# Sharing the one-hot construction of the matrix build between VectorE and GpSimd, and moving the node-stage steps within the layer loops

A Trainium2 kernel in raw Bass, reviewed for correctness before it was run.

## The reference

~~~python
import numpy as np
import jax
import jax.numpy as jnp
def _softmax(x, axis=-1):
    return jax.nn.softmax(x, axis=axis)
def _gelu(x):
    return jax.nn.gelu(x, approximate=True)
def _silu(x):
    return jax.nn.silu(x)
def _sigmoid(x):
    return jax.nn.sigmoid(x)
def _layernorm(x, axis=-1, eps=1e-05):
    m = jnp.mean(x, axis=axis, keepdims=True)
    v = jnp.var(x, axis=axis, keepdims=True)
    return (x - m) / jnp.sqrt(v + eps)
def _scatter_add(tgt, idx, src, axis=0):
    return tgt.at[idx].add(src)
def _segment_sum(src, seg, n):
    return jax.ops.segment_sum(src, seg, n)
kernel_name = 'mk_gnn_preln_d2_gnn_r8_3f8e70'
def setup_inputs(seed: int=0):
    np.random.seed(seed)
    _w = jnp.asarray
    def _rec_inputs():
        import jax
        import jax.numpy as jnp
        _gk = jax.random.key(seed)
        x = -0.000202 + 1 * jax.random.normal(jax.random.fold_in(_gk, 1), (12500, 64), jnp.float32)
        _s = jax.random.randint(jax.random.fold_in(_gk, 2), (100000,), 0, 12500, jnp.int32)
        _d = jax.random.randint(jax.random.fold_in(_gk, 3), (100000,), 0, 12500, jnp.int32)
        _loop = jnp.arange(12500, dtype=jnp.int32)
        src = jnp.concatenate([_s, _d, _loop])
        dst = jnp.concatenate([_d, _s, _loop])
        _o = jnp.argsort(dst, stable=True)
        src = src[_o]
        dst = dst[_o]
        edge_attr_64 = -9.77346e-05 + 0.999888 * jax.random.normal(jax.random.fold_in(_gk, 11), (212500, 64), jnp.float32)
        return (x, src, dst, edge_attr_64)
    x, src, dst, edge_attr_64 = _rec_inputs()
    def _L0_gnn_setup():
        import jax, jax.numpy as jnp
        import numpy as np
        N_NODES = 12500
        N_EDGES = 200000
        D = 64
        N_LAYERS = 3
        def _sage_conv(x, src, dst, Wl, Wr, b, n_nodes):
            msgs = x[src]
            summed = jax.ops.segment_sum(msgs, dst, num_segments=n_nodes)
            cnt = jax.ops.segment_sum(jnp.ones(src.shape[0], x.dtype), dst, num_segments=n_nodes)
            agg = summed / jnp.maximum(cnt, 1.0)[:, None]
            return agg @ Wl + x @ Wr + b
        key = jax.random.key(seed)
        k1, k2, k3, k4 = jax.random.split(key, 4)
        x = jax.random.normal(k1, (N_NODES, D), dtype=jnp.float32)
        edge_index = jax.random.randint(k2, (2, N_EDGES), 0, N_NODES, dtype=jnp.int64)
        scale = 1.0 / np.sqrt(D)
        Wl = jax.random.normal(k3, (N_LAYERS, D, D), dtype=jnp.float32) * scale
        Wr = jax.random.normal(k4, (N_LAYERS, D, D), dtype=jnp.float32) * scale
        b = jnp.zeros((N_LAYERS, D), dtype=jnp.float32)
        return {'x': x, 'edge_index': edge_index, 'Wl': Wl, 'Wr': Wr, 'b': b}
    _L0_gnn_all = _L0_gnn_setup()
    _L0_gnn_in = {k: v for k, v in _L0_gnn_all.items() if k in ('Wl', 'Wr', 'b')}
    del _L0_gnn_all
    def _L1_gnn_setup():
        import jax, jax.numpy as jnp
        import numpy as np
        N_NODES = 6250
        N_EDGES = 100000
        H_DIM = 64
        def scatter_mean(e, receiver, num_segments):
            sums = jax.ops.segment_sum(e, receiver, num_segments=num_segments)
            counts = jax.ops.segment_sum(jnp.ones((e.shape[0],), e.dtype), receiver, num_segments=num_segments)
            return sums / jnp.maximum(counts, 1.0)[:, None]
        key = jax.random.key(seed)
        ks = jax.random.split(key, 10)
        h = H_DIM
        v = jax.random.normal(ks[0], (N_NODES, h), dtype=jnp.float32)
        e = jax.random.normal(ks[1], (N_EDGES, h), dtype=jnp.float32)
        edge_index = jax.random.randint(ks[2], (2, N_EDGES), 0, N_NODES, dtype=jnp.int64)
        def glorot(k, shape):
            fan_in, fan_out = shape
            lim = np.sqrt(6.0 / (fan_in + fan_out)).astype(np.float32)
            return jax.random.uniform(k, shape, jnp.float32, -lim, lim)
        W0 = glorot(ks[3], (2 * h, h))
        b0 = jnp.zeros((h,), jnp.float32)
        W1 = glorot(ks[4], (h, h))
        b1 = jnp.zeros((h,), jnp.float32)
        W2 = glorot(ks[5], (h, h))
        b2 = jnp.zeros((h,), jnp.float32)
        return {'v': v, 'edge_index': edge_index, 'e': e, 'W0': W0, 'b0': b0, 'W1': W1, 'b1': b1, 'W2': W2, 'b2': b2}
    _L1_gnn_all = _L1_gnn_setup()
    _L1_gnn_in = {k: v for k, v in _L1_gnn_all.items() if k in ('W0', 'b0', 'W1', 'b1', 'W2', 'b2')}
    del _L1_gnn_all
    return {'x': x, 'src': src, 'dst': dst, 'edge_attr_64': edge_attr_64, 'L0_gnn_Wl': _L0_gnn_in['Wl'], 'L0_gnn_Wr': _L0_gnn_in['Wr'], 'L0_gnn_b': _L0_gnn_in['b'], 'L1_gnn_W0': _L1_gnn_in['W0'], 'L1_gnn_b0': _L1_gnn_in['b0'], 'L1_gnn_W1': _L1_gnn_in['W1'], 'L1_gnn_b1': _L1_gnn_in['b1'], 'L1_gnn_W2': _L1_gnn_in['W2'], 'L1_gnn_b2': _L1_gnn_in['b2']}
def reference(x, src, dst, edge_attr_64, L0_gnn_Wl, L0_gnn_Wr, L0_gnn_b, L1_gnn_W0, L1_gnn_b0, L1_gnn_W1, L1_gnn_b1, L1_gnn_W2, L1_gnn_b2):
    import jax
    import jax.numpy as jnp
    def _L0_gnn_ref(x, edge_index, Wl, Wr, b):
        import jax, jax.numpy as jnp
        import numpy as np
        N_NODES = 12500
        N_EDGES = 200000
        D = 64
        N_LAYERS = 3
        def _sage_conv(x, src, dst, Wl, Wr, b, n_nodes):
            msgs = x[src]
            summed = jax.ops.segment_sum(msgs, dst, num_segments=n_nodes)
            cnt = jax.ops.segment_sum(jnp.ones(src.shape[0], x.dtype), dst, num_segments=n_nodes)
            agg = summed / jnp.maximum(cnt, 1.0)[:, None]
            return agg @ Wl + x @ Wr + b
        src, dst = (edge_index[0], edge_index[1])
        n = x.shape[0]
        h = x
        for i in range(N_LAYERS - 1):
            h = _sage_conv(h, src, dst, Wl[i], Wr[i], b[i], n)
            h = jax.nn.relu(h)
        h = _sage_conv(h, src, dst, Wl[-1], Wr[-1], b[-1], n)
        return h
    def _L1_gnn_ref(v, edge_index, e, W0, b0, W1, b1, W2, b2):
        import jax, jax.numpy as jnp
        import numpy as np
        N_NODES = 6250
        N_EDGES = 100000
        H_DIM = 64
        def scatter_mean(e, receiver, num_segments):
            sums = jax.ops.segment_sum(e, receiver, num_segments=num_segments)
            counts = jax.ops.segment_sum(jnp.ones((e.shape[0],), e.dtype), receiver, num_segments=num_segments)
            return sums / jnp.maximum(counts, 1.0)[:, None]
        receiver = edge_index[1]
        agg = scatter_mean(e, receiver, v.shape[0])
        x = jnp.concatenate([agg, v], axis=-1)
        x = jax.nn.relu(x @ W0 + b0)
        x = jax.nn.relu(x @ W1 + b1)
        x = x @ W2 + b2
        return x
    edge_index = jnp.stack([src, dst])
    h = jnp.maximum(_layernorm(x, axis=-1), 0.0)
    x = x + _L0_gnn_ref(h, edge_index, L0_gnn_Wl, L0_gnn_Wr, L0_gnn_b)
    h = jnp.maximum(_layernorm(x, axis=-1), 0.0)
    x = x + _L1_gnn_ref(h, edge_index, edge_attr_64, L1_gnn_W0, L1_gnn_b0, L1_gnn_W1, L1_gnn_b1, L1_gnn_W2, L1_gnn_b2)
    return x
_drawn_inputs = setup_inputs
def setup_inputs(seed=0):
    import zlib
    import numpy as np
    out = dict(_drawn_inputs(seed))
    spreads = {'L0_gnn_b': (0.0, 0.1),
     'L1_gnn_b0': (0.0, 0.1),
     'L1_gnn_b1': (0.0, 0.1),
     'L1_gnn_b2': (0.0, 0.1)}
    factors = {}
    for name, (base, spread) in spreads.items():
        noise = np.random.default_rng([zlib.crc32(name.encode()), seed]).standard_normal(out[name].shape)
        drawn = base * np.exp(spread * noise) if base else spread * noise
        out[name] = jnp.asarray(drawn.astype(out[name].dtype))
    for name, factor in factors.items():
        out[name] = (out[name] * factor).astype(out[name].dtype)
    return out
~~~

## The kernel before

This version passed the check below.

Parts that the change does not touch are left out, as marked.

~~~python
from contextlib import ExitStack
import concourse.bass as bass
from concourse import mybir
F32 = mybir.dt.float32
F16 = mybir.dt.float16
F8 = mybir.dt.float8e4
I32 = mybir.dt.int32
U8 = mybir.dt.uint8
ALU = mybir.AluOpType
ACT = mybir.ActivationFunctionType
AX = mybir.AxisListType
N = 12500
E = 212500
D = 64
LAYERS = 3
EPS = 1e-5
GP = 125
GT = N // GP
GE = E // GP
P = 128
LO = 125
HI = N // LO
G = 5
BLOCK = 500
NB = N // BLOCK
GROUPS = BLOCK // G
COLS = (HI + 1) * G
SUBS = BLOCK // LO
PAIR = 2
UNITS = GROUPS // PAIR
OH_SLOTS = 5
PS_SLOTS = 2
ROW = 425
ROWS = E // ROW
COUNT_BITS = 87.5
LOW_SCALE = 2048.0
MAX_H = 60000.0
CHUNKS = 5
CHUNK = HI // CHUNKS
SC = 4
SR = 17
NS = NB * SC
SPAN = 152
DMA_P = 112
assert LO * SR * NS == E and GROUPS * G * NB == N and ROW * ROWS == E
def dense_path(nc, x, src, dst, attr, Wl, Wr, b, W0, b0, W1, b1, W2, b2, out, verdict, used, kept):
    with ExitStack() as ctx:
        def sb(name, shape, dt=F32, stack=ctx):
            return stack.enter_context(nc.sbuf_tensor(name, shape, dt))
        def pb(name, shape, dt=F32, stack=ctx):
            return stack.enter_context(nc.psum_tensor(name, shape, dt))
        def sem(name, stack=ctx):
            used.append(stack.enter_context(nc.semaphore(name)))
            return used[-1]
        def pool_dma_sem(name):
            return kept.enter_context(nc.semaphore(name))
        matrix = nc.dram_tensor("matrix", (NB, P, HI * BLOCK), U8).ap()
        h_T = [nc.dram_tensor(f"h_T{i}", (D, N), F32).ap() for i in range(LAYERS)]
        rcnt_d = nc.dram_tensor("rcnt_d", (1, N), F32).ap()
        H = [sb(f"H{i}", [LO, HI, 2 * D], F16) for i in range(2)]
# ... lines 61 to 73 left out
        flags = sb("flags", [P, 4])
        ps_build = [pb(f"ps_build{i}", [P, PAIR, 512]) for i in range(PS_SLOTS)]
        ps_S = [pb(f"ps_S{i}", [P, 512]) for i in range(2)]
        ps_mix = pb("ps_mix", [P, 512])
        ps_turn = pb("ps_turn", [P, 512])
        constants = sem("constants")
        sp_turns, act_turns, pe_turns, pool_turns = sem("sp_turns"), sem("act_turns"), sem("pe_turns"), sem("pool_turns")
        def by_tile(a):
            return a.rearrange("(h p) d -> p h d", p=LO)
        with ExitStack() as part:
            def psb(name, shape, dt=F32):
                return sb("p_" + name, shape, dt, part)
            X = psb("X", [LO, HI, D])
            Y = psb("Y", [LO, HI, D])
# ... lines 88 to 181 left out
            def _(pe):
# ... lines 183 to 188 left out
                for t in range(NB):
                    if t >= 2:
                        pe.wait_ge(h_copied, t - 1)
                    for k in range(SUBS):
                        last = nc.tensor.transpose(ps_build[t % 2][0:D, 0, LO * k:LO * (k + 1)], Y[:, SUBS * t + k, :], ident[0:LO, 0:LO])
                    last.then_inc(h_turned, 1)
                pe.wait_ge(c_ok, 1)
                for t in range(NB):
# ... lines 197 to 313 left out
        def load_chunk(sp, l, t, c):
            at = slice(c * CHUNK * BLOCK, (c + 1) * CHUNK * BLOCK)
            sp.dma_start(A0[:, at].bitcast(U8), matrix[bass.ds(t, 1), :, at].rearrange("o p c -> (o p) c")).then_inc(chunk_in[l - 1][c], 16)
        def hold(eng, turns, sem_, value, *more):
            eng.wait_ge(sem_, value)
            for s_, v_ in more:
# ... lines 320 to 336 left out
        def node_pe_mix(pe, nd, l, j):
            hold(pe, pe_turns, nd.scaled[0], j + 1, (nd.scaled[1], j + 1), (nd.hT_in, 16 * j + 16))
            for k in range(SUBS):
                to, at = ps_mix[0:LO, D * k:D * (k + 1)], slice(LO * k, LO * (k + 1))
                nc.tensor.matmul(to, scaled[0][:, at], wl[:, l, :], start=True, stop=False)
                nc.tensor.matmul(to, scaled[1][:, at], wl[:, l, :], start=False, stop=False)
                last = nc.tensor.matmul(to, hT_in[:, at], wr[:, l, :], start=False, stop=True)
            last.then_inc(nd.mixed, 1)
        def node_pe_turn(pe, nd, j):
            hold(pe, pe_turns, nd.acted, j + 1)
            for k in range(SUBS):
                last = nc.tensor.transpose(ps_turn[0:D, LO * k:LO * (k + 1)], h_rows[:, k, :], ident[0:LO, 0:LO])
            last.then_inc(nd.turned, 1)
        def node_dve_scale(dve, nd, half, j):
            dve.wait_ge(nd.in_, 16 * j + 16)
# ... lines 352 to 367 left out
        def node_act_turn(act, nd, j):
            act.wait_ge(nd.turned, j + 1)
            act.wait_ge(nd.free, j + 1)
            nc.scalar.copy(hT_out[:, :], ps_turn[0:D, 0:BLOCK]).then_inc(nd.copied, 1)
        def node_pool(pool, nd, l, j):
            hold(pool, pool_turns, nd.high, j + 1)
            nc.gpsimd.tensor_scalar(big[:, :, :], halves[:, :, 0:D], LOW_SCALE, None, ALU.mult).then_inc(nd.big, 1)
            hold(pool, pool_turns, nd.low, j + 1)
            nc.gpsimd.tensor_copy(H[(l + 1) % 2][:, bass.ds(SUBS * j, SUBS), :], halves[:, :, :]).then_inc(nd.placed, 1)
        def node_sp_load(sp, nd, l, j, first=False):
            if not first:
                hold(sp, sp_turns, nd.scaled[0], j, (nd.scaled[1], j), (nd.mixed, j))
            sp.dma_start(rcb[:, :], rcnt_d[0:1, bass.ds(BLOCK * j, BLOCK)].broadcast_to((P, BLOCK))).then_inc(nd.in_, 16)
            sp.dma_start(hT_in[0:D, :], h_T[l][:, bass.ds(BLOCK * j, BLOCK)]).then_inc(nd.hT_in, 16)
        def node_sp_store(sp, nd, l, j):
            hold(sp, sp_turns, nd.copied, j + 1)
            sp.dma_start(h_T[l + 1][:, bass.ds(BLOCK * j, BLOCK)], hT_out[:, :]).then_inc(nd.stored, 16)
            hold(sp, nd.free, nd.stored, 16 * j + 16)
        with ExitStack() as part:
            iota_c = sb("iota_c", [P, 512], F16, part)
            onehot_c = sb("onehot_c", [P, OH_SLOTS, PAIR, COLS], F16, part)
            onehot_l = sb("onehot_l", [P, OH_SLOTS, PAIR, P], F16, part)
            rowmax = sb("rowmax", [P, NB], F32, part)
            colx = sb("colx", [P, 2, GROUPS], F32, part)
            def bs(name):
                return sem("b_" + name, part)
            iota_ok, onehots, built, evacuated, agged, rows_ok = (
                bs("iota_ok"), bs("onehots"), bs("built"), bs("evacuated"), bs("agged"), bs("rows_ok"))
            a_stored = [bs("a_stored0"), bs("a_stored1")]
            colx_ok = bs("colx_ok")
            nd = Node(0, part)
            A = [A0[:, :], A1]
            countrow = [a[:, HI * BLOCK:(HI + 1) * BLOCK].bitcast(U8) for a in A]
            block = part.enter_context(nc.Block())
            def turns(eng, body):
                body(0, 0)
                body(1, 1)
                with eng.Fori(1, (NB - 1) // 2) as m:
                    body(m * 2, 0)
                    body(m * 2 + 1, 1)
                for i in range(NB - 1, NB + 2):
                    body(i, i % 2)
            def does(i, lag):
                return 0 <= i - lag < NB if isinstance(i, int) else True
            @block.sync
            def _(sp):
                def body(i, par):
                    if does(i, 1):
                        hold(sp, sp_turns, evacuated, i * UNITS)
                        for c in range(CHUNKS):
                            at = slice(c * CHUNK * BLOCK, (c + 1) * CHUNK * BLOCK)
                            sp.dma_start(matrix[bass.ds(i - 1, 1), :, at].rearrange("o p c -> (o p) c"),
                                         A[1 - par][:, at].bitcast(U8)).then_inc(a_stored[1 - par], 16)
                        node_sp_load(sp, nd, 0, i - 1, first=isinstance(i, int) and i == 1)
                    if does(i, 2):
                        node_sp_store(sp, nd, 0, i - 2)
                turns(sp, body)
                sp.wait_ge(a_stored[0], 16 * CHUNKS * ((NB + 1) // 2))
                sp.wait_ge(a_stored[1], 16 * CHUNKS * (NB // 2))
                sp.wait_ge(nd.summed[1], NB)
                sp.wait_ge(rows_ok, NB)
                for c in range(CHUNKS):
                    load_chunk(sp, 1, 0, c)
                sp.wait_ge(nd.stored, 16 * NB)
            @block.gpsimd
            def _(pool):
                nc.gpsimd.iota(iota_c[:, :], pattern=[[1, 512]], base=0, channel_multiplier=0,
                               allow_small_or_imprecise_dtypes=True).then_inc(iota_ok, 1)
                nc.gpsimd.memset(onehot_c[:, :, :, BLOCK:BLOCK + 1], 1.0).then_inc(iota_ok, 1)
                nc.gpsimd.memset(onehot_c[:, :, :, BLOCK + 1:COLS], 0.0).then_inc(iota_ok, 1)
                pool.sem_inc(nd.free, 1)
                pool.sem_inc(nd.placed, 1)
                def body(i, par):
                    if does(i, 2):
                        node_pool(pool, nd, 0, i - 2)
                turns(pool, body)
            @block.tensor
            def _(pe):
                pe.wait_ge(iota_ok, 4)
                def body(i, par):
                    for k in range(UNITS):
                        if does(i, 0):
                            slot = k % OH_SLOTS
                            pe.wait_ge(onehots, i * UNITS + k + 1)
                            if not (isinstance(i, int) and i == 0 and k < PS_SLOTS):
                                pe.wait_ge(evacuated, i * UNITS + k + 1 - PS_SLOTS)
                            for g in range(PAIR):
                                last = nc.tensor.matmul(ps_build[k % PS_SLOTS][:, g, 0:COLS], onehot_l[:, slot, g, :],
                                                        onehot_c[:, slot, g, :], start=True, stop=True)
                            last.then_inc(built, 1)
                        if does(i, 1):
                            if k == 0:
                                more = [(nd.scaled[0], i - 1)] if not (isinstance(i, int) and i == 1) else []
                                hold(pe, pe_turns, evacuated, i * UNITS, *more)
                            if k == UNITS // 2 and not (isinstance(i, int) and i == 1):
                                hold(pe, pe_turns, nd.scaled[1], i - 1)
                            half = k // (UNITS // 2)
                            for q in range(2):
                                h = 2 * k + q
                                last = nc.tensor.matmul(ps_S[half][:, 0:BLOCK], H[0][:, h, :], A[1 - par][0:LO, h * BLOCK:(h + 1) * BLOCK],
                                                        start=h % (HI // 2) == 0, stop=h % (HI // 2) == HI // 2 - 1)
                            if k % (UNITS // 2) == UNITS // 2 - 1:
                                last.then_inc(nd.summed[half], 1)
                        if does(i, 2) and k == 8:
                            node_pe_mix(pe, nd, 0, i - 2)
                        if does(i, 2) and k == 18:
                            node_pe_turn(pe, nd, i - 2)
                turns(pe, body)
            @block.scalar
            def _(act):
                def body(i, par):
                    for k in range(UNITS):
                        if does(i, 0):
                            more = []
                            if k == 0 and not (isinstance(i, int) and i < 2):
                                more = [(nd.summed[1], i - 1)]
                                more.append((rows_ok, i - 1))
                                more.append((a_stored[par], (i - par) * (8 * CHUNKS)))
                            hold(act, act_turns, built, i * UNITS + k + 1, *more)
                            to = A[par].rearrange("p (h g f) -> p g h f", h=HI + 1, f=G)[:, PAIR * k:PAIR * (k + 1), :, :]
                            nc.scalar.activation(to, ps_build[k % PS_SLOTS][:, :, 0:COLS].rearrange("p g (h f) -> p g h f", f=G),
                                                 ACT.Copy, saturate=True).then_inc(evacuated, 1)
                        if does(i, 2) and k == 10:
                            node_act_relu(act, nd, i - 2)
                        if does(i, 2) and k == 22:
                            node_act_turn(act, nd, i - 2)
                turns(act, body)
            @block.vector
            def _(dve):
                nc.vector.memset(hT_in[D:D + 1, :], 1.0).then_inc(iota_ok, 1)
                dve.wait_ge(iota_ok, 4)
                def body(i, par):
                    if does(i, 0):
                        if not (isinstance(i, int) and i == 0):
                            dve.wait_ge(built, i * UNITS)
                        nc.vector.tensor_copy(colx[:, 0, :], col[:, bass.ds(i * GROUPS, GROUPS)])
                        nc.vector.tensor_copy(colx[:, 1, :], low[:, bass.ds(i * GROUPS, GROUPS)]).then_inc(colx_ok, 1)
                        dve.wait_ge(colx_ok, i + 1)
                    for k in range(UNITS):
                        if does(i, 0):
                            slot = k % OH_SLOTS
                            if not (isinstance(i, int) and i == 0 and k < OH_SLOTS):
                                dve.wait_ge(built, i * UNITS + k + 1 - OH_SLOTS)
                            for g in range(PAIR):
                                at = PAIR * k + g
                                nc.vector.tensor_scalar(onehot_c[:, slot, g, 0:BLOCK], iota_c[:, 0:BLOCK], colx[:, 0, at:at + 1], None, ALU.is_equal)
                                last = nc.vector.tensor_scalar(onehot_l[:, slot, g, :], iota_c[:, 0:P], colx[:, 1, at:at + 1], None, ALU.is_equal)
                            last.then_inc(onehots, 1)
                        if does(i, 1) and k == UNITS // 2 + 4:
                            node_dve_scale(dve, nd, 0, i - 1)
                        if does(i, 1) and k == 2:
                            dve.wait_ge(evacuated, i * UNITS)
                            nc.vector.tensor_reduce(rowmax[:, bass.ds(i - 1, 1)], countrow[1 - par], AX.X, ALU.max).then_inc(rows_ok, 1)
                        if does(i, 2) and k == 3:
                            node_dve_scale(dve, nd, 1, i - 2)
                        if does(i, 2) and k == 26:
                            node_dve_low(dve, nd, i - 2)
                turns(dve, body)
                dve.wait_ge(rows_ok, NB)
                nc.vector.tensor_reduce(flags[:, 2:3], rowmax[:, :], AX.X, ALU.max).then_inc(rows_ok, 1)
        def layer(l):
            last_layer = l == LAYERS - 1
            with ExitStack() as part:
                def ls(name):
                    return sem(f"l{l}_{name}", part)
# ... lines 533 to 536 left out
                consumed = [ls(f"consumed{c}") for c in range(CHUNKS - 1)] + [nd.summed[1]]
                if last_layer:
                    x_in = lsb("x_in", [LO, SUBS, D])
                    x1 = lsb("x1", [LO, SUBS, D])
# ... lines 541 to 552 left out
                    p0, y0_ok, p1, y1_ok, p2, x1b_ok, out_ok, out_stored, out_free, step = (
                        ls("p0"), ls("y0_ok"), ls("p1"), ls("y1_ok"), ls("p2"), ls("x1b_ok"), ls("out_ok"),
                        pool_dma_sem("l2_out_stored"), ls("out_free"), ls("step"))
                else:
                    iota_s = lsb("iota_s", [P, SPAN], F16)
                    edges = lsb("edges", [LO, 2, SR, D])
# ... lines 559 to 565 left out
                SE = A1S[:, :]
# ... lines 567 to 591 left out
                def _(pool):
# ... lines 593 to 600 left out
                    def body(t):
                        if multiplies(t):
                            if has_node(t):
                                more = [(aggd, t)] if last_layer else []
                                hold(pool, pool_turns, nd.scaled[0], t, (nd.scaled[1], t), (nd.mixed, t), *more)
                            pool.dma_start(rcb[:, :], rcnt_d[0:1, bass.ds(t * BLOCK, BLOCK)].broadcast_to((P, BLOCK))).then_inc(nd.in_, 16)
                            pool.dma_start(hT_in[0:D, :], h_T[l][:, bass.ds(t * BLOCK, BLOCK)]).then_inc(nd.hT_in, 16)
                            if last_layer:
                                if has_node(t):
                                    hold(pool, pool_turns, x1_ok, t)
                                pool.dma_start(x_in[:, :, :], x.rearrange(node_rows, k=SUBS, p=LO)[bass.ds(t, 1), :, :, :]
                                               .rearrange("o p k d -> (o p) k d")).then_inc(x_ok, 16)
                        if has_node(t) and not last_layer:
                            node_pool(pool, nd, l, t - 1)
                            hold(pool, pool_turns, nd.copied, t)
                            pool.dma_start(h_T[l + 1][:, bass.ds((t - 1) * BLOCK, BLOCK)], hT_out[:, :]).then_inc(nd.stored, 16)
                            hold(pool, nd.free, nd.stored, t * 16)
                        if has_node(t) and last_layer:
                            hold(pool, pool_turns, x1_ok, t)
                            nc.gpsimd.tensor_tensor(x1b[:, :, :], x1[:, :, :], b2_bc[:, :, :], ALU.add).then_inc(x1b_ok, 1)
                            hold(pool, pool_turns, out_ok, t)
                            pool.dma_start(out.rearrange(node_rows, k=SUBS, p=LO)[bass.ds(t - 1, 1), :, :, :]
                                           .rearrange("o p k d -> (o p) k d"), result[:, :, :]).then_inc(out_stored, 16)
                            hold(pool, out_free, out_stored, t * 16)
                    turns(pool, body)
                    if last_layer:
                        pool.wait_ge(out_stored, 16 * NB)
                    else:
                        pool.wait_ge(nd.stored, 16 * NB)
                def superchunk(pe, t, k):
                    slot = k % 2
                    waits = [(esplit, t * SC + k + 1)]
                    if not (isinstance(t, int) and t == 0 and k < 2):
                        waits.append((eadded, t * SC + k - 1))
                    hold(pe, pe_turns, hot, t * SC + k + 1, *waits)
                    for r in range(SR):
                        last = nc.tensor.matmul(ps_build[slot][:, 0, 0:SPAN], edge_halves[:, slot, r, :], onehot[:, slot, r, :],
                                                start=r == 0, stop=r == SR - 1)
                    last.then_inc(esummed, 1)
                @block.tensor
                def _(pe):
                    def body(t):
                        for h in range(HI):
                            half, c = h // (HI // 2), h // CHUNK
                            if multiplies(t):
                                if h % (HI // 2) == 0 and has_node(t):
                                    hold(pe, pe_turns, nd.scaled[half], t)
                                if h % CHUNK == 0:
                                    hold(pe, pe_turns, loaded[c], t * 16 + 16)
                                last = nc.tensor.matmul(ps_S[half][:, 0:BLOCK], H[l % 2][:, h, :], A0[0:LO, h * BLOCK:(h + 1) * BLOCK],
                                                        start=h % (HI // 2) == 0, stop=h % (HI // 2) == HI // 2 - 1)
                                if h % CHUNK == CHUNK - 1 and h < HI - 1:
                                    last.then_inc(consumed[c], 1)
                                if h % (HI // 2) == HI // 2 - 1:
                                    last.then_inc(nd.summed[half], 1)
                                if not last_layer and h % 25 == 20:
                                    superchunk(pe, t, h // 25)
                            if not has_node(t):
                                continue
                            j = t - 1
                            if h == 4:
                                node_pe_mix(pe, nd, l, j)
                            if h == 30 and not last_layer:
                                node_pe_turn(pe, nd, j)
                            if last_layer:
                                if h == 40:
                                    hold(pe, pe_turns, normed, t)
                                    for k in range(SUBS):
                                        last2 = nc.tensor.transpose(ps_turn[0:D, LO * k:LO * (k + 1)], xc[:, k, :], ident[0:LO, 0:LO])
                                    last2.then_inc(turned2, 1)
                                if h == 52:
                                    hold(pe, pe_turns, h2_ok, t, (aggd, t))
                                    nc.tensor.matmul(ps_build[0][0:D, 0, 0:BLOCK], w0a[:, :], agg[:, :], start=True, stop=False)
                                    nc.tensor.matmul(ps_build[0][0:D, 0, 0:BLOCK], w0v[:, :], h2T[:, :], start=False, stop=True).then_inc(p0, 1)
                                if h == 64:
                                    hold(pe, pe_turns, y0_ok, t)
                                    nc.tensor.matmul(ps_build[0][0:D, 1, 0:BLOCK], w1[:, :], y0[:, :], start=True, stop=True).then_inc(p1, 1)
                                if h == 76:
                                    hold(pe, pe_turns, y1_ok, t)
                                    for k in range(SUBS):
                                        last2 = nc.tensor.matmul(ps_build[1][0:LO, 0, D * k:D * (k + 1)], y1[:, LO * k:LO * (k + 1)], w2[:, :],
                                                                 start=True, stop=True)
                                    last2.then_inc(p2, 1)
                    turns(pe, body)
                @block.scalar
                def _(act):
# ... lines 687 to 690 left out
                    def body(t):
                        if multiplies(t) and not last_layer:
                            if not has_node(t):
                                fetch(t, 0)
                                fetch(t, 1)
                            for k in range(SC):
                                slot = k % 2
                                act.wait_ge(edges_in[slot], (t * (SC // 2) + k // 2 + 1) * 32)
                                if not (isinstance(t, int) and t == 0 and k < 2):
                                    act.wait_ge(esummed, t * SC + k - 1)
                                nc.scalar.activation(edge_halves[:, slot, :, 0:D], edges[:, slot, :, :], ACT.Copy).then_inc(ehigh, 1)
                                act.wait_ge(eresid, t * SC + k + 1)
                                nc.scalar.activation(edge_halves[:, slot, :, D:2 * D], edges[:, slot, :, :], ACT.Copy,
                                                     scale=LOW_SCALE).then_inc(esplit, 1)
                                act.wait_ge(esplit, t * SC + k + 1)
                                if k < 2:
                                    fetch(t, k + 2)
                                elif not is_last(t):
                                    fetch(t + 1, k - 2)
                                if has_node(t):
                                    if k == 1:
                                        node_act_relu(act, nd, t - 1)
                                    if k == 2:
                                        node_act_turn(act, nd, t - 1)
                        elif not last_layer:
                            node_act_relu(act, nd, t - 1)
                            node_act_turn(act, nd, t - 1)
                        if has_node(t) and last_layer:
                            act.wait_ge(centred, t)
                            nc.scalar.activation(sq[:, :, :], xc[:, :, :], ACT.Square).then_inc(squared, 1)
# ... lines 721 to 731 left out
                def _(dve):
                    def hots(t, k):
                        slot = k % 2
                        dve.wait_ge(edges_in[slot], (t * (SC // 2) + k // 2 + 1) * 32)
                        nc.vector.tensor_reduce(emax[:, bass.ds(t * SC + k, 1)], edges[:, slot, :, :], AX.XY, ALU.max,
                                                apply_absolute_value=True).then_inc(emaxed, 1)
                        dve.wait_ge(emaxed, t * SC + k + 1)
                        dve.wait_ge(ehigh, t * SC + k + 1)
                        nc.vector.tensor_tensor(edges[:, slot, :, :], edges[:, slot, :, :], edge_halves[:, slot, :, 0:D],
                                                ALU.subtract).then_inc(eresid, 1)
                        if not (isinstance(t, int) and t == 0 and k < 2):
                            dve.wait_ge(esummed, t * SC + k - 1)
                        nc.vector.tensor_copy(relx[:, slot, :], rel[:, bass.ds(t * (SC * SR) + k * SR, SR)]).then_inc(relx_ok, 1)
                        dve.wait_ge(relx_ok, t * SC + k + 1)
                        for r in range(SR):
                            last = nc.vector.tensor_scalar(onehot[:, slot, r, :], iota_s[0:LO, :], relx[:, slot, r:r + 1], None, ALU.is_equal)
                        last.then_inc(hot, 1)
                    def add(t, k):
                        base = dve.value_load(base_i[0:1, bass.ds(t * SC + k, 1)], min_val=0, max_val=N - 1)
                        at = SE[:, bass.ds(base, SPAN)]
                        dve.wait_ge(esummed, t * SC + k + 1)
                        nc.vector.tensor_tensor(at, at, ps_build[k % 2][:, 0, 0:SPAN], ALU.add).then_inc(eadded, 1)
                        dve.wait_ge(eadded, t * SC + k + 1)
                    if not last_layer:
                        dve.wait_ge(zeroed, 2)
                    def steps(t, n, ins):
                        ins.then_inc(step, 1)
                        dve.wait_ge(step, (t - 1) * 5 + n)
                    def body(t):
                        if has_node(t):
                            node_dve_scale(dve, nd, 1, t - 1)
                        if has_node(t) and last_layer:
                            nc.vector.tensor_tensor(agg[:, :], SE[:, bass.ds((t - 1) * BLOCK, BLOCK)], rcb[:, :], ALU.mult).then_inc(aggd, 1)
                            wide = (LO, SUBS, D)
# ... lines 766 to 768 left out
                                                    x_in[:, :, :], ALU.add).then_inc(x1_ok, 1)
                            dve.wait_ge(x1_ok, t)
                            steps(t, 1, nc.vector.tensor_reduce(st[:, 0, :], x1[:, :, :], AX.X, ALU.add))
                            steps(t, 2, nc.vector.tensor_scalar(st[:, 0, :], st[:, 0, :], 1.0 / D, None, ALU.mult))
                            nc.vector.tensor_tensor(xc[:, :, :], x1[:, :, :], st[:, 0, :].unsqueeze(2).broadcast_to(wide),
                                                    ALU.subtract).then_inc(centred, 1)
                            dve.wait_ge(squared, t)
                            steps(t, 3, nc.vector.tensor_reduce(st[:, 1, :], sq[:, :, :], AX.X, ALU.add))
                            nc.vector.tensor_scalar(st[:, 1, :], st[:, 1, :], 1.0 / D, EPS, ALU.mult, ALU.add).then_inc(varied, 1)
                            dve.wait_ge(rooted, t)
                            steps(t, 4, nc.vector.reciprocal(st[:, 2, :], st[:, 1, :]))
                            nc.vector.tensor_tensor(xc[:, :, :], xc[:, :, :], st[:, 2, :].unsqueeze(2).broadcast_to(wide),
                                                    ALU.mult).then_inc(normed, 1)
                        if multiplies(t) and not last_layer:
                            if not has_node(t):
                                hots(t, 0)
                            hots(t, 1)
                            add(t, 0)
                            if has_node(t):
                                node_dve_low(dve, nd, t - 1)
                            hots(t, 2)
                            node_dve_scale(dve, nd, 0, t)
                            add(t, 1)
                            hots(t, 3)
                            add(t, 2)
                            if not is_last(t):
                                hots(t + 1, 0)
                            add(t, 3)
                        elif not last_layer:
                            node_dve_low(dve, nd, t - 1)
                        if multiplies(t) and last_layer:
                            node_dve_scale(dve, nd, 0, t)
                        if has_node(t) and last_layer:
                            dve.wait_ge(x1b_ok, t)
                            dve.wait_ge(p2, t)
                            dve.wait_ge(out_free, t)
                            nc.vector.tensor_tensor(result[:, :, :], ps_build[1][0:LO, 0, 0:SUBS * D].rearrange("p (k d) -> p k d", d=D),
                                                    x1b[:, :, :], ALU.add).then_inc(out_ok, 1)
                            steps(t, 5, nc.vector.tensor_copy(st[:, 2, 0:1], st[:, 2, 1:2]))
                    turns(dve, body)
                    if not last_layer:
                        dve.wait_ge(emaxed, NS)
                        nc.vector.tensor_reduce(top[:, 1:2], emax[:, :], AX.X, ALU.max).then_inc(emaxed, 1)
# ... lines 812 to 840 left out
def general_path(nc, x, src, dst, attr, Wl, Wr, b, W0, b0, W1, b1, W2, b2, out):
    with ExitStack() as ctx:
        def sb(name, shape, dt=F32):
            return ctx.enter_context(nc.sbuf_tensor("g_" + name, shape, dt))
        def pb(name, shape, dt=F32):
            return ctx.enter_context(nc.psum_tensor("g_" + name, shape, dt))
        def sem(name):
            return ctx.enter_context(nc.semaphore("g_" + name))
        table = nc.dram_tensor("g_table", (N, D), F32).ap()
        sums = [nc.dram_tensor(f"g_sums{i}", (N + GP, D + 1), F32).ap() for i in range(LAYERS + 1)]
        by_part = "(p t) d -> p t d"
        X = sb("X", [GP, GT, D])
        H = sb("H", [GP, GT, D])
        S = sb("S", [GP, GT, D + 1])
# ... lines 855 to 897 left out
        with ExitStack() as part:
            varied = part.enter_context(nc.semaphore("g_varied"))
            rooted = part.enter_context(nc.semaphore("g_rooted"))
            dve_step = part.enter_context(nc.semaphore("g_dve_step0"))
            zeroed = part.enter_context(nc.semaphore("g_zeroed"))
            normed = part.enter_context(nc.semaphore("g_normed"))
            stored = part.enter_context(nc.semaphore("g_stored0"))
# ... lines 905 to 964 left out
        def edge_block(i):
            with ExitStack() as part:
                def s(name):
                    return part.enter_context(nc.semaphore(f"g_{name}{i}"))
# ... lines 969 to 1018 left out
        def node_block(i):
            last = i == LAYERS
            with ExitStack() as part:
                def s(name):
                    return part.enter_context(nc.semaphore(f"g_{name}n{i}"))
# ... lines 1024 to 1030 left out
                def _(sp):
# ... lines 1032 to 1034 left out
                    sp.wait_ge(done, 1)
                    sp.dma_start(to_dram.rearrange(by_part, p=GP), (X if last else H)[:, :, :]).then_inc(stored, 16)
                    sp.wait_ge(stored, 16)
                @block.tensor
# ... lines 1039 to 1105 left out
def both_paths(nc, *args):
    with ExitStack() as ctx:
        verdict = ctx.enter_context(nc.sbuf_tensor("verdict", [1, 1], I32))
        cleared = ctx.enter_context(nc.semaphore("cleared"))
# ... lines 1110 to 1132 left out
_INS = ['x', 'src', 'dst', 'edge_attr_64', 'L0_gnn_Wl', 'L0_gnn_Wr', 'L0_gnn_b', 'L1_gnn_W0', 'L1_gnn_b0',
        'L1_gnn_W1', 'L1_gnn_b1', 'L1_gnn_W2', 'L1_gnn_b2']
def kernel(**inputs):
# ... lines 1136 to 1141 left out
    for name in _INS:
        a = _np.ascontiguousarray(inputs[name])
        arrays[f"in_{name}"] = a
        args.append(nc.dram_tensor(f"in_{name}", a.shape, _mybir.dt.from_np(a.dtype), kind="ExternalInput").ap())
    out = nc.dram_tensor("out_0", (N, D), _mybir.dt.float32, kind="ExternalOutput").ap()
# ... lines 1147 to 1150 left out
~~~

## The change

In the build stage VectorE makes every one-hot operand. The change gives GpSimd the row one-hot (`onehot_l`) of one ring slot in five, counted by a new semaphore `pool_onehots`, so VectorE has less to do per unit. In the layer loops the TensorE mix and turn steps move to later positions among the block matmuls, and VectorE prepares edge superchunk 2 before the low-half step. The aim is that engines reach these waits when the awaited data is already there.

~~~diff
--- before.py
+++ after.py
@@ -28,8 +28,9 @@
 SUBS = BLOCK // LO
 PAIR = 2
 UNITS = GROUPS // PAIR
 OH_SLOTS = 5
+POOL_SLOT = 4
 PS_SLOTS = 2
 ROW = 425
 ROWS = E // ROW
 COUNT_BITS = 87.5
@@ -393,9 +394,9 @@
                 return sem("b_" + name, part)
             iota_ok, onehots, built, evacuated, agged, rows_ok = (
                 bs("iota_ok"), bs("onehots"), bs("built"), bs("evacuated"), bs("agged"), bs("rows_ok"))
             a_stored = [bs("a_stored0"), bs("a_stored1")]
-            colx_ok = bs("colx_ok")
+            colx_ok, pool_onehots = bs("colx_ok"), bs("pool_onehots")
             nd = Node(0, part)
             A = [A0[:, :], A1]
             countrow = [a[:, HI * BLOCK:(HI + 1) * BLOCK].bitcast(U8) for a in A]
             block = part.enter_context(nc.Block())
@@ -437,10 +438,19 @@
                 nc.gpsimd.memset(onehot_c[:, :, :, BLOCK + 1:COLS], 0.0).then_inc(iota_ok, 1)
                 pool.sem_inc(nd.free, 1)
                 pool.sem_inc(nd.placed, 1)
                 def body(i, par):
-                    if does(i, 2):
-                        node_pool(pool, nd, 0, i - 2)
+                    for k in range(UNITS):
+                        if does(i, 0) and k % OH_SLOTS == POOL_SLOT:
+                            more = [(built, i * UNITS + k + 1 - OH_SLOTS)] if not (isinstance(i, int) and i == 0 and k < OH_SLOTS) else []
+                            hold(pool, pool_turns, colx_ok, i + 1, *more)
+                            for g in range(PAIR):
+                                at = PAIR * k + g
+                                last = nc.gpsimd.tensor_scalar(onehot_l[:, POOL_SLOT, g, :], iota_c[:, 0:P], colx[:, 1, at:at + 1],
+                                                               None, ALU.is_equal)
+                            last.then_inc(pool_onehots, 1)
+                        if does(i, 2) and k == 28:
+                            node_pool(pool, nd, 0, i - 2)
                 turns(pool, body)
             @block.tensor
             def _(pe):
                 pe.wait_ge(iota_ok, 4)
@@ -448,8 +458,10 @@
                     for k in range(UNITS):
                         if does(i, 0):
                             slot = k % OH_SLOTS
                             pe.wait_ge(onehots, i * UNITS + k + 1)
+                            if slot == POOL_SLOT:
+                                pe.wait_ge(pool_onehots, i * (UNITS // OH_SLOTS) + k // OH_SLOTS + 1)
                             if not (isinstance(i, int) and i == 0 and k < PS_SLOTS):
                                 pe.wait_ge(evacuated, i * UNITS + k + 1 - PS_SLOTS)
                             for g in range(PAIR):
                                 last = nc.tensor.matmul(ps_build[k % PS_SLOTS][:, g, 0:COLS], onehot_l[:, slot, g, :],
@@ -509,10 +521,11 @@
                             if not (isinstance(i, int) and i == 0 and k < OH_SLOTS):
                                 dve.wait_ge(built, i * UNITS + k + 1 - OH_SLOTS)
                             for g in range(PAIR):
                                 at = PAIR * k + g
-                                nc.vector.tensor_scalar(onehot_c[:, slot, g, 0:BLOCK], iota_c[:, 0:BLOCK], colx[:, 0, at:at + 1], None, ALU.is_equal)
-                                last = nc.vector.tensor_scalar(onehot_l[:, slot, g, :], iota_c[:, 0:P], colx[:, 1, at:at + 1], None, ALU.is_equal)
+                                last = nc.vector.tensor_scalar(onehot_c[:, slot, g, 0:BLOCK], iota_c[:, 0:BLOCK], colx[:, 0, at:at + 1], None, ALU.is_equal)
+                                if slot != POOL_SLOT:
+                                    last = nc.vector.tensor_scalar(onehot_l[:, slot, g, :], iota_c[:, 0:P], colx[:, 1, at:at + 1], None, ALU.is_equal)
                             last.then_inc(onehots, 1)
                         if does(i, 1) and k == UNITS // 2 + 4:
                             node_dve_scale(dve, nd, 0, i - 1)
                         if does(i, 1) and k == 2:
@@ -657,14 +670,14 @@
                                     superchunk(pe, t, h // 25)
                             if not has_node(t):
                                 continue
                             j = t - 1
-                            if h == 4:
+                            if h == (10 if last_layer else 32):
                                 node_pe_mix(pe, nd, l, j)
-                            if h == 30 and not last_layer:
+                            if h == 62 and not last_layer:
                                 node_pe_turn(pe, nd, j)
                             if last_layer:
-                                if h == 40:
+                                if h == 44:
                                     hold(pe, pe_turns, normed, t)
                                     for k in range(SUBS):
                                         last2 = nc.tensor.transpose(ps_turn[0:D, LO * k:LO * (k + 1)], xc[:, k, :], ident[0:LO, 0:LO])
                                     last2.then_inc(turned2, 1)
@@ -783,11 +796,11 @@
                             if not has_node(t):
                                 hots(t, 0)
                             hots(t, 1)
                             add(t, 0)
+                            hots(t, 2)
                             if has_node(t):
                                 node_dve_low(dve, nd, t - 1)
-                            hots(t, 2)
                             node_dve_scale(dve, nd, 0, t)
                             add(t, 1)
                             hots(t, 3)
                             add(t, 2)
~~~

## The check

The check is the build for the chip, then a run in the instruction-level simulator with its race detector on. The run must end, and the outputs must be finite and agree with the reference within bounds. The ways it can end:

A. it passes
B. a data race: two accesses to the same memory (SBUF, PSUM or DRAM) that nothing orders, a PSUM bank conflict among them
C. a semaphore race: a wait that different increments can meet, or an increment or clear that is not ordered with a wait and can change what the wait sees
D. deadlock or hang: instructions wait on each other for ever, whether the build finds the cycle, the simulator stops, or the run times out
E. NaN or inf turns up in an output or on the way
F. wrong values: finite, but they differ from the reference by more than the check allows
G. a read of memory that was never written or still holds another tile's data, or an access out of bounds
H. the build refuses the kernel: no space, an operand or instruction that the hardware rules do not allow, or a check of the builder such as low-precision accumulation
I. the chip stops the program with an error

## The review, before the run

**Slot 4 of `onehot_l`.** GpSimd is now its only writer and TensorE its only reader.
- RAW: `pe.wait_ge(pool_onehots, i * (UNITS // OH_SLOTS) + k // OH_SLOTS + 1)` gives 10i+1 at k=4 and 10i+10 at k=49. GpSimd increments 10 times a trip, 250 in all, so the counts agree.
- WAR: GpSimd holds `built >= i*50 + k - 4`, so unit k-5, the last reader, is done. At k=4, i=1 this is 50, which is unit 49 of trip 0.
- VectorE skips slot 4, and `last` falls back to the second `onehot_c` write. `onehots` still gets one increment per unit.

**`colx`.** GpSimd waits `colx_ok >= i+1`, signalled by the second VectorE copy; the first precedes it in VectorE's queue. VectorE rewrites `colx` after `built >= i*UNITS`. Unit 49 is a slot-4 unit and waits for `pool_onehots`, so every GpSimd read of the old values comes first.

**`iota_c`.** GpSimd writes it and now reads it with no direct wait on `iota_ok`. VectorE passes `dve.wait_ge(iota_ok, 4)`, which needs all four increments, before it signals `colx_ok`. The hold on `colx_ok` therefore orders GpSimd's read after its own iota.

**Deadlock in the build.** `node_pool` now sits at k=28, behind the one-hots for k=4 to 24.
- The k=24 hold needs only 20 units of the trip built. VectorE has signalled 27 units by the time it enters `node_dve_low` at k=26, so GpSimd reaches `node_pool`.
- `nd.high` follows ScalarE's k=10 relu, which follows TensorE's k=8 mix.
- While GpSimd waits for `nd.low`, TensorE can stall at k=29. VectorE at k=26 needs only 22 units built and then `nd.big` and `nd.acted`, so the wait ends.
- Trips 25 and 26 skip the one-hots and still run `node_pool`.

**Layers 0 < l < last, mix at h=32, turn at h=62.**
- TensorE order is superchunk 0 (h=20), mix (32), superchunk 1 (45), `ps_S[0]` complete (49), turn (62), superchunk 2 (70), superchunk 3 (95).
- ScalarE needs the mix after its k=1 split and the turn after its k=2 split. Of ScalarE's splits, superchunks 0 and 1 need only 0 and 1 (besides VectorE's one-hots and earlier adds), so TensorE reaches both points. Superchunk 3 needs ScalarE k=3, after a turn that is already issued.
- GpSimd's loads for t wait for `nd.mixed >= t`. `node_dve_scale(dve, nd, 0, t)` needs those loads and the sum at h=49, both after h=32 without a cycle.
- `ps_mix` reuse: the previous trip's turn waited for `nd.acted`, so ScalarE has read the old mix.
- `scaled` reuse: VectorE waits for `nd.in_`, whose load was held on `nd.mixed`.

**`hots(t, 2)` before the low step.** It needs `ehigh` 4t+3 and `esummed` 4t+1. ScalarE gets there after relu(t-1), which needs the mix and earlier-node state, not low(t-1). The low step then waits for `nd.big`, which GpSimd makes from `nd.high`. Slot and `relx` waits are unchanged.

**Last layer, mix at 10 and transpose at 44.** `normed` needs the mix and does not need the sum at h=49. The h=52, 64 and 76 steps keep their order. The previous trip's waits on `normed` and `h2_ok` still protect `ps_mix` and `ps_turn`.

**Operands and numerics.** The GpSimd call has the VectorE call's shapes: [128,128] fp16 in and out, with a [128,1] fp32 scalar. All operands are in SBUF, so the Trainium skill's PSUM page, which bars GpSimd from PSUM, is not in play. Integers up to 127 are exact in fp16. Port sharing with VectorE costs time only.

**Least trust.** The GpSimd pair of `tensor_scalar` calls deserves the least. Only the g=1 call increments `pool_onehots`, so g=0 relies on in-order completion. The Trainium skill's GPSIMD page says the cores are not synchronised between instructions. However, each core takes instructions in order and completion needs all eight cores, so finishing g=1 implies g=0 finished. The pointer-scalar `is_equal` on GpSimd also has no visible precedent in this kernel, only the immediate `mult` form.

A 0.84, B 0.05, C 0.01, D 0.03, E 0.01, F 0.01, G 0.01, H 0.03, I 0.01.

Forecast: A.

## The result

The version passed the check.

## Which parts matter

Each of these was run through the same check:

- the change without its part at lines 441 to 442 (from `if does(i, 2):`) of the kernel before: deadlocked ("DeadlockException: Deadlock detected! / simulate(): machine quiescent with 17 timeline(s) still parked — deadlock: /   core 0 I-1077: parked on SemWait { wait: SyncWait { sync_type: semaphore, id: 155, ant_name: Some("b_evacuated"), wait_mode: sem_ge_imm, wait_value: Some(50), wait_reg: None }, receive_overhead_ns: 0 }")
- the change without its part at lines 452 to 452 (from `if not (isinstance(i, int) and i == 0 and k < PS_SLOTS):`) of the kernel before: failed with a data race ("RaceCondition: Single-core race (core 0) / READ(onehot_l) without proper synchronization with prior op WRITE(onehot_l) which is Pool instruction #89, but this READ is only synchronized with Pool instructions through #88. / Prior Instruction I-1240 :  PL TensorScalarPtr out=[dt.float16@onehot_l_set+1024:[[1280, 128], [1, 128]]] in=[dt.float16@iota_c_set:[[512, 128], [1, 128]], dt.float32@colx_set+108:[[200, 128], [1, 1]]] op0=AluOpType.is_equal reverse0=False op1=AluOpType.bypass reverse1=False apply_transpose=False is_tensor_scalar_addr=False is_scalar_t")

## Why

The version passed as a whole. Two variants with a part left out show two of the parts the split rests on, the new producer and TensorE's wait on it. The rest is read from the code.

**Slot 4 of `onehot_l`, write then read.** VectorE used to write both one-hots, so `onehots` covered both. For slot 4 it now covers only `onehot_c`. The GpSimd half is ordered by `pe.wait_ge(pool_onehots, i * (UNITS // OH_SLOTS) + k // OH_SLOTS + 1)`. With 50 units and five slots, the wait asks for 10i+1 at k=4 and 10i+10 at k=49, and GpSimd gives ten increments a trip.

Without that wait the check reported a race on `onehot_l`. The write it names is at `onehot_l_set+1024`, which is slot 4, g=0 (4 × 2 × 128). Its scalar is at `colx_set+108`, which is row 1, `at` = 8, so k=4. The address does not show the trip, because `colx` has the same address in every trip.

**The new GpSimd loop.** With the old body kept, nothing increments `pool_onehots`, and the run deadlocked.
- In code order TensorE passes units 0 to 3 of trip 0 and stops before the matmuls of unit 4, so `built` and `evacuated` end at 4.
- VectorE stops at k=9 of trip 0, where it needs five units built.
- The printed wait is for `b_evacuated` at 50. Of the printed waits that ask for 50, only SP's in trip 1 can be reached, since SP has no work in trip 0. That it is SP is an elimination; the message does not name the engine.

**Slot 4, read then write.** GpSimd holds `built` at `i * UNITS + k + 1 - OH_SLOTS`, so unit k-5, the last reader of the slot, is finished. Dropping this term would let it overwrite weights still being read (not run).

**`colx`.** GpSimd reads after `colx_ok` reaches i+1. VectorE rewrites it only after `dve.wait_ge(built, i * UNITS)`. All 50 units of the previous trip are built by then, and the slot-4 ones had waited for GpSimd.

**Place of `node_pool`.** GpSimd runs it in order with its one-hots. `nd.high` for block i-2 cannot precede the mix, which TensorE issues at k=8, after its slot-4 wait at k=4. At the head of the body, `node_pool` would block the one-hot of k=4 that TensorE needs to get there (not run).

At k=28 the one-hots for k=4 to 24 are already out. VectorE enters its low step after k=26, which needs 22 units built, so slot-4 units 4, 9, 14 and 19. TensorE may wait at k=29 for GpSimd, which waits for `nd.low`, but VectorE's low step does not need unit 29. The bodies of `node_dve_low` and `node_act_relu` are left out, so their exact waits are inferred from the names and from the pass.

**Moved layer steps.** In the middle layer (l=1) the mix (h=32) lies after superchunk 0 (h=20) and before superchunk 1 (h=45); the turn (h=62) lies before superchunk 2 (h=70). ScalarE needs the mix after its k=1 split and the turn after its k=2 split. Of ScalarE's splits, superchunks 0 and 1 need only 0 and 1 (besides VectorE's one-hots and earlier adds), so ScalarE's order closes no cycle with these places. `hots(t, 2)` needs `ehigh` 4t+3, which ScalarE gives after the relu, and the relu comes before the low step.

No run shown isolates the moved mix, the moved turns or the `hots` swap. That they pass the check together is shown; what each does alone, and any gain in time, is not.

## On a chip

The Trainium skill's SBUF page says GpSimd and a VectorE instruction in a 2-port mode take turns on a shared port pair, so whether moving one row one-hot in five to GpSimd saves time is open. One increment on the g=1 call stands for both calls: the skill's GPSIMD page ties completion to all eight cores, but no chip run is shown that confirms it for this pair.

## The review in hindsight

The forecast was right. Two steps decided it. The first was the count of `pool_onehots` against its wait, 10i+1 to 10i+10. The second was the walk through `node_pool` at k=28, with 20 and 22 units built set against TensorE's stall at k=29. The two left-out runs agree with the first: a missing producer deadlocks and a missing wait races at slot 4.

The place named as least trusted, the GpSimd `tensor_scalar` pair, was a fair choice. The race message prints the call as `TensorScalarPtr` with `is_equal` on `PL`, so the build accepts the form without visible precedent, and the full version passes with only the g=1 call signalling.

There is one small flaw. The review states "and then `nd.big`" and "`nd.high` follows ScalarE's k=10 relu" as facts, although the bodies that would show this are left out. It also did not work out that `node_pool` left at the head of the body, ahead of the one-hots, would on the same inference close a cycle (not run).

## What to carry to other kernels

When part of an operand's production moves to another engine, the old producer's increments no longer cover it: check that something orders the consumer after the new producer. Here that was a new wait, and leaving it out gave a race on the moved slot. Count the new increments per trip against the waits, since a wait without its producer stopped the whole pipeline, and the wait printed in the message (`b_evacuated` at 50) was not the wait on the missing increments. When the new producer already has blocking work in its queue, check which of its later signals that work needs in order to finish.
